# A change to a kernel

A Trainium2 kernel in raw Bass. Each change is traced through the code before it is run; then its result is given, and at the end why.

## The inputs

From the reference program:

~~~python
kernel_name = 'mk_early_fusion_d4_tok_img1024_r4_4bd99d'
~~~

The reference program's inputs, by name, type and shape:

~~~text
x: float32 [32, 3, 96, 96]
txt: float32 [32, 77, 256]
L0_tok_W: float32 [256, 768]
L0_tok_b: float32 [256]
L0_attn_Wq: float32 [256, 256]
L0_attn_bq: float32 [256]
L0_attn_Wk: float32 [256, 256]
L0_attn_bk: float32 [256]
L0_attn_Wv: float32 [256, 256]
L0_attn_bv: float32 [256]
L0_attn_Wo: float32 [256, 256]
L0_attn_bo: float32 [256]
L0_ffn_router_w: float32 [256, 16]
L0_ffn_router_b: float32 [16]
L0_ffn_w_gate: float32 [16, 256, 352]
L0_ffn_w_up: float32 [16, 256, 352]
L0_ffn_w_down: float32 [16, 352, 256]
L0_ffn_sw_gate: float32 [256, 352]
L0_ffn_sw_up: float32 [256, 352]
L0_ffn_sw_down: float32 [352, 256]
L1_attn_f_in_w: float32 [1024, 256]
L1_attn_f_conv_w: float32 [512, 4]
L1_attn_f_conv_b: float32 [512]
L1_attn_f_xproj_w: float32 [48, 512]
L1_attn_f_dt_w: float32 [512, 16]
L1_attn_f_dt_b: float32 [512]
L1_attn_f_A_log: float32 [512, 16]
L1_attn_f_D: float32 [512]
L1_attn_f_out_w: float32 [256, 512]
L1_attn_b_in_w: float32 [1024, 256]
L1_attn_b_conv_w: float32 [512, 4]
L1_attn_b_conv_b: float32 [512]
L1_attn_b_xproj_w: float32 [48, 512]
L1_attn_b_dt_w: float32 [512, 16]
L1_attn_b_dt_b: float32 [512]
L1_attn_b_A_log: float32 [512, 16]
L1_attn_b_D: float32 [512]
L1_attn_b_out_w: float32 [256, 512]
L1_ffn_fast_b: float32 [16, 16]
L1_ffn_w_fc: float32 [1024, 256]
L1_ffn_w_proj: float32 [256, 1024]
L1_ffn_u: float32 [1024, 16]
L1_ffn_v: float32 [16, 256]
L1_ffn_gate: float32 []
L2_attn_W_Q: float32 [256, 256]
L2_attn_W_K: float32 [256, 256]
L2_attn_W_V: float32 [256, 256]
L2_ffn_Wr: float32 [256, 8]
L2_ffn_br: float32 [8]
L2_ffn_W1: float32 [8, 256, 1024]
L2_ffn_b1: float32 [8, 1024]
L2_ffn_W2: float32 [8, 1024, 256]
L2_ffn_b2: float32 [8, 256]
L3_attn_time_decay: float32 [256]
L3_attn_time_first: float32 [256]
L3_attn_w_tk: float32 [256, 256]
L3_attn_w_tv: float32 [256, 256]
L3_attn_w_tr: float32 [256, 256]
L3_attn_w_ck: float32 [256, 1024]
L3_attn_w_cv: float32 [1024, 256]
L3_attn_w_cr: float32 [256, 256]
L3_attn_ln1_g: float32 [256]
L3_attn_ln1_b: float32 [256]
L3_attn_ln2_g: float32 [256]
L3_attn_ln2_b: float32 [256]
L3_attn_mix_k: float32 [1, 1, 256]
L3_attn_mix_v: float32 [1, 1, 256]
L3_attn_mix_r: float32 [1, 1, 256]
L3_attn_cmix_k: float32 [1, 1, 256]
L3_attn_cmix_r: float32 [1, 1, 256]
L3_ffn_w_q: float32 [2048, 256]
L3_ffn_keys: float32 [8, 64, 2, 128]
L3_ffn_expert_down: float32 [4096, 256]
L3_ffn_expert_up: float32 [4096, 256]
L3_ffn_norm_w: float32 [256]
~~~

## The kernel

This version passes the check below. Parts that the changes do not touch are left out, as marked.

~~~python
from collections import namedtuple
from contextlib import ExitStack
import numpy as np
import concourse.bass as bass
from concourse import mybir
F32 = mybir.dt.float32
BF16 = mybir.dt.bfloat16
U32 = mybir.dt.uint32
I32 = mybir.dt.int32
ALU = mybir.AluOpType
ACT = mybir.ActivationFunctionType
AX = mybir.AxisListType
P = 128
B = 32
# ... lines 15 to 17 left out
N = IMG + TXT
T = B * N
D = 256
DK = D // P
GB = 4
GT = GB * N
# ... lines 24 to 26 left out
EXP_LN = "natural_log_exp_and_others"
class Stage:
    def __init__(self, nc, name):
        self.nc, self.name, self.stack, self.sems = nc, name, ExitStack(), []
# ... lines 31 to 34 left out
    def sbuf(self, name, shape, dt=F32):
        return self.stack.enter_context(self.nc.sbuf_tensor(f"{self.name}_{name}", shape, dt))
    def psum(self, name, shape=(P, 512), dt=F32):
        return self.stack.enter_context(self.nc.psum_tensor(f"{self.name}_{name}", list(shape), dt))
    def sem(self, name):
        s = self.stack.enter_context(self.nc.semaphore(f"{self.name}_{name}"))
        self.sems.append(s)
        return s
    def clear(self, pool_dmas=False):
# ... lines 44 to 54 left out
        with self.nc.Block(no_gpsimd_drain=True) as block:
# ... lines 56 to 62 left out
    def __init__(self, st, mean_ps, var_ps, name="ln", width=GT, square=None, out=None):
# ... lines 64 to 80 left out
    def tensor_var(self, nc, pe, ones, at=1):
# ... lines 82 to 86 left out
    def scalar(self, nc, act, eps_col, at=1):
# ... lines 88 to 90 left out
    def scalar_root(self, nc, act, eps_col, at=1):
# ... lines 92 to 99 left out
    def vector_centre(self, nc, dve, x_all, at=1):
# ... lines 101 to 104 left out
    def vector_scale(self, nc, dve, at=1):
# ... lines 106 to 115 left out
            def _(pool):
                nc.gpsimd.memset(c["ones"][:, :], 1.0 / D).then_inc(done, 1)
                nc.gpsimd.memset(c["eps"][:, :], LN_EPS).then_inc(done, 1)
                nc.gpsimd.memset(c["ident"][:, :], 0.0).then_inc(zero_done, 1)
                pool.wait_ge(zero_done, 1)
                nc.gpsimd.affine_select(out=c["ident"][:, :], in_=c["ident"][:, :], compare_op=ALU.not_equal, fill=1.0,
                                        base=0, pattern=[[-1, P]], channel_multiplier=1).then_inc(done, 1)
                pool.wait_ge(done, 3)
        st.clear()
def tok_and_l0_attn(nc, h, c, h_text, patches, w_t, bias, wq, wk, wv, wo, biases, cos, sin, even):
    H, HD = 16, 16
    UNITS = GB * 4
    PAIRS = UNITS // 2
    ALL_PAIRS = GROUPS * PAIRS
    SWAPPED = [i ^ 1 for i in range(32)]
    LAG = 3
    with Stage(nc, "at0") as st:
# ... lines 133 to 138 left out
        ps = [st.psum(f"ps{i}") for i in range(8)]
# ... lines 140 to 160 left out
        CB = 8
# ... lines 162 to 169 left out
                def _(sp):
                    for i in range(B // CB):
                        sp.dma_start(px[:, :, i * CB * IMG:(i + 1) * CB * IMG], patches[:, :, i * CB * IMG:(i + 1) * CB * IMG])\
                            .then_inc(px_in[i], 16)
                    for x, src in (("wq", wq), ("wk", wk), ("wv", wv), ("wo", wo)):
                        sp.dma_start(W[x][:, :, :], src.rearrange("(k p) n -> p k n", p=P)).then_inc(w_in, 16)
                    sp.dma_start(bs[:, :, :], biases).then_inc(w_in, 16)
                    sp.dma_start(cs[:, :, :], cos).then_inc(w_in, 16)
                    sp.dma_start(sn[:, :, :], sin).then_inc(w_in, 16)
                    sp.dma_start(ev[:, :], even).then_inc(w_in, 16)
                    sp.wait_ge(w_in, 128)
                @block.tensor
                def _(pe):
                    pe.wait_ge(patch_w_in, 32)
                    for i in range(B // CB):
                        pe.wait_ge(px_in[i], 16)
                        for m in range(DK):
                            for k in range(KB):
                                mm = nc.tensor.matmul(ps[2 * i + m][:, 0:CB * IMG], w[:, k, m * P:(m + 1) * P],
                                                      px[:, k, i * CB * IMG:(i + 1) * CB * IMG], start=(k == 0), stop=(k == KB - 1))
                            mm.then_inc(mm_done, 1)
                @block.gpsimd
                def _(pool):
                    nc.gpsimd.memset(v[:, :, :, :, :, :, :], 0.0).then_inc(ones_set, 1)
# ... lines 194 to 208 left out
                def _(dve):
                    dve.wait_ge(w_in, 128)
                    nc.vector.tensor_scalar(evs[:, :], ev[:, :], -HD ** -0.5, None, ALU.mult).then_inc(scaled, 1)
# ... lines 212 to 217 left out
        with nc.Block(no_gpsimd_drain=True) as block:
# ... lines 219 to 515 left out
def l2_attn_and_ffn(nc, h, c, wq, wk, wv, wr, br, w1, b1, w2, b2, row_expert):
    MASKED = -1e30
    E = wr.shape[1]
    HID = w1.shape[3]
    HB = HID // P
# ... lines 521 to 523 left out
    with Stage(nc, "l2") as st:
        W = {x: st.sbuf(x, [P, DK, D]) for x in ("wq", "wk", "wv")}
        mask = st.sbuf("mask", [N, N])
        ps = [st.psum(f"ps{i}") for i in range(8)]
# ... lines 528 to 533 left out
        low = st.sbuf("low", [N, GB, N])
# ... lines 535 to 543 left out
        UP_BANK, DOWN_BANK = ps[0:4], ps[4:6]
# ... lines 545 to 574 left out
        with nc.Block() as block:
# ... lines 576 to 593 left out
            def _(pool):
                nc.gpsimd.memset(mask[:, :], 0.0).then_inc(zero, 1)
                pool.wait_ge(zero, 1)
                nc.gpsimd.affine_select(out=mask[:, :], in_=mask[:, :], compare_op=ALU.is_ge, fill=MASKED,
                                        base=0, pattern=[[-1, N]], channel_multiplier=1).then_inc(masked, 1)
                for g in range(GROUPS):
                    rows = slice(g * GB, (g + 1) * GB)
                    pool.wait_ge(s["best_done"], g + 1)
                    nc.gpsimd.dma_start(row_expert[rows, :], best[:, g % 2, 0:1]).then_inc(s["sent"], 16)
                    pool.wait_ge(s["sent"], 16 * (g + 1))
                    nc.gpsimd.dma_start(ids[0:1, rows], row_expert[rows, :].rearrange("b a -> a b")).then_inc(s["id_in"], 16)
                pool.wait_ge(s["id_in"], 16 * GROUPS)
# ... lines 606 to 631 left out
                        mm = nc.tensor.transpose(ps[S_BANK][0:N, b * N:(b + 1) * N], pr[:, b, :], c["ident"][0:N, 0:N])
# ... lines 633 to 808 left out
            def _(dve):
# ... lines 810 to 891 left out
                for r in range(B):
                    g, i = r // GB + AHEAD, r % GB
                    if g < GROUPS:
                        if i == 1:
                            centre(g)
                        if i == 2:
                            scale(g)
# ... lines 899 to 903 left out
                                                       in1=at, op0=ALU.add, op1=ALU.add).then_inc(s["res_done"], 1)
# ... lines 905 to 911 stand in the diff
    FB = [(f, min(P, F - f)) for f in range(0, F, P)]
    NF = len(FB)
    C = -(-5 * T * TOPK // (4 * E))
    STRIDE = slots_in.shape[0] // (E + 1)
# ... lines 916 to 921 left out
    with Stage(nc, "moe") as st:
        ps = [st.psum(f"ps{i}") for i in range(8)]
# ... lines 924 to 934 left out
        with Stage(nc, "rt") as sr:
# ... lines 936 to 947 left out
            with Stage(nc, "rn") as sn:
                LAG = 2
# ... lines 950 to 954 left out
                loaded, zeroed, mean_mm, centred_done, square_done, var_mm, log_done, rstd_done, normed_done = (
                    sn.sem(x) for x in ("loaded", "zeroed", "mean_mm", "centred_done", "square_done", "var_mm", "log_done", "rstd_done",
                                        "normed_done"))
                score_mm, score_done, turned, rows_done = (sn.sem(x) for x in ("score_mm", "score_done", "turned", "rows_done"))
                with nc.Block(no_gpsimd_drain=True) as block:
                    @block.sync
                    def _(sp):
                        sp.dma_start(w_r[:, :, :], router_w.rearrange("(k p) e -> p k e", p=P)).then_inc(loaded, 16)
                        sp.dma_start(b_r[:, :], router_b.to_broadcast([N, E])).then_inc(loaded, 16)
                        sp.dma_start(shared_gu[:, :, :, :], gate_up[E:E + 1, :, :, :, :].rearrange("e p k g f -> (e p) k g f"))\
                            .then_inc(shared_in, 16)
                        sp.dma_start(shared_dn[:, :, :], down[E:E + 1, :, :, :].rearrange("e p k n -> (e p) k n")).then_inc(shared_in, 16)
                        sp.wait_ge(zeroed, 1)
                        for e in range(E + 1):
                            sp.dma_start(slots_in[e * STRIDE:(e + 1) * STRIDE, :].rearrange("(a p) d -> p a d", p=P),
                                         zeros[:, :, :]).then_inc(filled, 16)
                        sp.wait_ge(loaded, 32)
                    @block.gpsimd
                    def _(pool):
                        nc.gpsimd.memset(zeros[:, :, :], 0.0).then_inc(zeroed, 1)
                        nc.gpsimd.memset(token_rows[:, :, :], 0.0).then_inc(zeroed, 1)
# ... lines 976 to 1066 left out
            with Stage(nc, "ch") as sc:
# ... lines 1068 to 1099 left out
                with nc.Block() as block:
                    @block.sync
                    def _(sp):
                        for e in range(2):
                            fetch_weights(sp, e, e, first_in)
                        sp.wait_ge(scattered, 16 * B * TOPK)
                        for e in range(2):
                            fetch_rows(sp, e, e, first_in)
                        sp.wait_ge(first_in, 2 * 64)
# ... lines 1109 to 1131 left out
                    def _(act):
                        act.wait_ge(step, 2)
                        nc.scalar.activation(ex[:, :, :], shifted[:, :, :], ACT.Exp).then_inc(counted, 1)
                        for i in range(HALVED):
                            act.wait_ge(half_mm, i + 1)
                            if i >= 2:
                                act.wait_ge(hid_done, NF * (i - 1))
                            for f, (_, fn) in enumerate(FB):
                                nc.scalar.activation(silu[0:fn, i % 2, f, :], half_bank(i, f, 0), ACT.Silu).then_inc(silu_done, 1)
# ... lines 1141 to 1176 left out
                    def _(dve):
# ... lines 1178 to 1235 left out
                        for k in range(TOPK):
# ... lines 1237 to 1249 left out
                            V.tensor_tensor(share[:, :, k], wk_[k][:, :], inside[k][:, :], ALU.mult).then_inc(spread_ready, 1)
# ... lines 1251 to 1258 left out
        with Stage(nc, "xp") as sx:
            xT = [sx.sbuf(f"xT{i}", [P, DK, C]) for i in range(2)]
            silu = sx.sbuf("silu", [P, 2, HALVES[0][1]])
            hid = [sx.sbuf(f"hid{i}", [P, NF, C]) for i in range(2)]
            rows_out = [sx.sbuf(f"rows_out{i}", [P, NT, D]) for i in range(2)]
            landed = [sx.sem(f"landed{i}") for i in range(2)]
            stored = [sx.sem(f"stored{i}") for i in range(2)]
            turned, xT_done, gate_mm, up_mm, silu_done, hid_done, down_mm, out_done = (
# ... lines 1267 to 1275 stand in the diff
                            fetch_weights(sp, e + 2, e % 2, landed[e % 2])
                            fetch_rows(sp, e + 2, e % 2, landed[e % 2])
                        sp.wait_ge(out_done, OUTS * (e + 1))
                        sp.dma_start(slots_out[e * C:e * C + FULL * P, :].rearrange("(a p) d -> p a d", p=P),
                                     rows_out[e % 2][:, 0:FULL, :]).then_inc(stored[e % 2], 16)
                        sp.dma_start(slots_out[e * C + FULL * P:e * C + FULL * P + LAST, :], rows_out[e % 2][0:LAST, FULL, :])\
# ... lines 1282 to 1285 left out
                def _(pe):
                    def turn(i):
# ... lines 1288 to 1291 left out
                        for t in range(NT):
                            for k in range(DK):
                                r = TILES[t][1]
# ... lines 1295 to 1304 stand in the diff
                                    pe.wait_ge(silu_done, u - 1)
                                for k in range(DK):
                                    mm = nc.tensor.matmul(ps[3 + u % 2][0:fn, 0:cn], w_gu[i % 2][:, k, 0, f0:f0 + fn],
# ... lines 1308 to 1313 left out
                                for k in range(DK):
                                    mm = nc.tensor.matmul(ps[5 + u % 2][0:fn, 0:cn], w_gu[i % 2][:, k, 1, f0:f0 + fn],
                                                          xT[i % 2][:, k, c0:c0 + cn], start=(k == 0), stop=(k == DK - 1))
# ... lines 1317 to 1322 stand in the diff
                            if t % 2 == 0 and (i or o == 2):
                                pe.wait_ge(out_done, OUTS * i + (0, 0, 1)[o])
                            for f, (f0, fn) in enumerate(FB):
                                mm = nc.tensor.matmul(ps[O_BANK[o]][0:r, (t % 2) * D:(t % 2 + 1) * D], hid[i % 2][0:fn, f, t0:t0 + r],
                                                      w_dn[i % 2][0:fn, f, :], start=(f == 0), stop=(f == NF - 1))
                            if t % 2 or t == NT - 1:
# ... lines 1329 to 1349 stand in the diff
                            (c0, cn), fn = HALVES[hf], FB[f][1]
                            dve.wait_ge(silu_done, u + 1)
# ... lines 1352 to 1357 stand in the diff
                            r = P if q < OUTS - 1 else LAST
# ... lines 1359 to 1362 left out
            sx.clear()
def mamba(nc, h, c, params, slots_out, share, from_slot):
    INNER = params[0]["in_t"].shape[1] // 2
    IB = INNER // P
    S = params[0]["a_log"].shape[2]
# ... lines 1368 to 1387 left out
    TOPK = share.shape[2]
# ... lines 1389 to 1391 left out
    with Stage(nc, "ssm_late") as sl, Stage(nc, "ssm_rows_in") as sg, Stage(nc, "ssm") as st:
# ... lines 1393 to 1402 left out
        through = [st.sbuf(f"through{d}", [P, IB, P]) for d in range(2)]
        one = st.sbuf("one", [P, 1])
        ps = [st.psum(f"ps{i}") for i in range(8)]
        Y_BANK, A_BANK, HS_BANK, XZ = ps[0:4], ps[4:6], ps[6], ps[7]
        norm = Norm(st, XZ, XZ)
        conv = st.sbuf("conv", [P, IB, GT])
        xc, z, step, du = ([st.sbuf(f"{x}{d}", [P, IB, GT]) for d in range(2)] for x in ("xc", "z", "step", "du"))
        dt_in = st.sbuf("dt_in", [R + 1, GT])
        bc_rows = st.sbuf("bc_rows", [BC, GT])
        mag = norm.square
        bc = st.sbuf("bc", [P, RING, 2, GT])
# ... lines 1414 to 1420 stand in the diff
                 "dt_mm", "mag_done", "ea_done", "sp_done", "step_done", "du_done",
                 "dA_done", "dbu_done", "scan_done", "hc_dve", "hc_pool", "y_dve", "y_pool", "starts_zero",
                 "yz_done", "o_mm", "res_done")
        s = {x: st.sem(x) for x in names}
# ... lines 1425 to 1430 left out
        def rows(ap):
# ... lines 1432 to 1491 left out
        def run(parts):
# ... lines 1493 to 1498 left out
            with nc.Block(no_gpsimd_drain=True) as block:
# ... lines 1500 to 1530 left out
                        nc.tensor.matmul(Y_BANK[j][:, 0:GT], c["ident"][:, :], hc[:, q % 2, j, :], start=False, stop=(n == S - 1))\
# ... lines 1532 to 1616 left out
                def _(act):
                    def decays(hf, i):
# ... lines 1619 to 1628 left out
                        nc.scalar.activation(rows(dA(i % 2))[:, :, lo:lo + N - 1],
                                             rows(step[hf.d][:, j, :])[:, :, lo:lo + N - 1], ACT.Exp,
                                             scale=decay[hf.d][:, j, n:n + 1]).then_inc(s["dA_done"], 1)
                    def beside(hf, i):
# ... lines 1633 to 1637 left out
                        if hf.norm_in is not None and i == RSTD:
# ... lines 1639 to 1641 left out
                            nc.scalar.activation(XZ[:, 0:GT], norm.log_var[:, :], ACT.Exp, scale=-0.5).then_inc(norm.rstd_ready, 1)
# ... lines 1643 to 1648 stand in the diff
                            m = Z_RAW.index(i)
                            act.wait_ge(s["z_mm"], IB * hf.fronts + m + 1)
                            if hf.out_cols is not None and m == 0:
                                act.wait_ge(s["yz_done"], IB * (hf.outs + 1))
                            nc.scalar.activation(z[f][:, m, :], XZ[:, 0:GT], ACT.Copy).then_inc(s["z_raw"], 1)
                        if i in SILU:
                            m0 = SILU.index(i) * IB // 2
                            if hf.front:
                                act.wait_ge(s["conv_step"], TAPS * (IB * hf.fronts + m0 + IB // 2))
                                nc.scalar.activation(xc[f][:, m0:m0 + IB // 2, :], conv[:, m0:m0 + IB // 2, :], ACT.Silu)\
                                    .then_inc(s["xc_done"], IB // 2)
# ... lines 1660 to 1750 left out
                def _(dve):
# ... lines 1752 to 1774 left out
                    def tap(hf, m, t):
                        f = 1 - hf.d
                        src, dst = rows(XZ[:, 0:GT]), rows(conv[:, m, :])
                        src, dst = ((src[:, :, 0:N - t], dst[:, :, t:N]) if f == 0 else
                                    (src[:, :, t:N], dst[:, :, 0:N - t]))
                        dve.wait_ge(s["conv_step"], TAPS * (IB * hf.fronts + m) + t)
                        nc.vector.scalar_tensor_tensor(out=dst, in0=src, scalar=conv_w[f][:, m, TAPS - 1 - t:TAPS - t],
                                                       in1=dst, op0=ALU.mult, op1=ALU.add).then_inc(s["conv_step"], 1)
                    def beside(hf, i):
# ... lines 1784 to 1786 left out
                        if hf.norm_in is not None and i == SCALE:
                            dve.wait_ge(norm.rstd_ready, hf.norms + 1)
                            nc.vector.tensor_tensor(norm.out[:, :, :], norm.centred[:, :, :],
                                                    XZ[:, 0:GT].unsqueeze(1).to_broadcast([P, DK, GT]), ALU.mult).then_inc(norm.ready, 1)
                        if hf.out_cols is not None and i in GATE:
                            j = GATES[GATE.index(i)]
                            if hf.r:
                                dve.wait_ge(s["y_pool"] if j < 2 else s["y_dve"], 2 * S * hf.r - 1 + j % 2)
# ... lines 1795 to 1800 stand in the diff
                            dve.wait_ge(s["o_mm"], DK * hf.outs + m + 1)
                            nc.vector.tensor_tensor(h[:, m, hf.out_cols], XZ[:, 0:GT], h[:, m, hf.out_cols], ALU.add)\
# ... lines 1803 to 1808 left out
                        if i in STEP:
                            m = STEP.index(i)
                            dve.wait_ge(s["sp_done"], IB * hf.fronts + m + 1)
                            nc.vector.scalar_tensor_tensor(out=step[f][:, m, :], in0=XZ[:, 0:GT], scalar=0.0,
                                                           in1=step[f][:, m, :], op0=ALU.max, op1=ALU.add).then_inc(s["step_done"], 1)
# ... lines 1814 to 1847 left out
                                    nc.vector.tensor_scalar(through[d][:, j, :], c["ident"][:, :], skip[d][:, j:j + 1], None, ALU.mult)\
# ... lines 1849 to 1853 left out
            st.clear()
# ... lines 1855 to 1857 left out
            halves.append((1, True, g + 1 < GROUPS, group_cols(g + 1) if g + 1 < GROUPS else None, group_cols(g)))
# ... lines 1859 to 1965 stand in the diff
        rest = st.sbuf("rest", [P, RING, GT])
        parts = st.sbuf("parts", [P, 2, HB, 3, GT], BF16)
        fc_done, relu_done, sq_done, first_done, rest_done, second_done, third_done, proj_done, res_done = (
            st.sem(x) for x in ("fc_done", "relu_done", "sq_done", "first_done", "rest_done", "second_done", "third_done",
# ... lines 1970 to 1975 left out
        with nc.Block(no_gpsimd_drain=True) as block:
            @block.tensor
            def _(pe):
# ... lines 1979 to 1988 left out
                def down(g, j):
# ... lines 1990 to 2050 left out
            def _(pool):
                for at in range(BLOCKS):
                    pool.wait_ge(second_done, at + 1)
                    nc.gpsimd.tensor_tensor(part(at, 2), rest[:, at % RING, :], part(at, 1), ALU.subtract).then_inc(third_done, 1)
# ... lines 2055 to 2089 left out
    HID = ck.shape[1]
    HB = HID // P
# ... lines 2092 to 2102 left out
        ps = [st.psum(f"ps{i}") for i in range(8)]
# ... lines 2104 to 2122 left out
        gate = st.sbuf("gate", [P, DK, GT])
# ... lines 2124 to 2135 left out
            def _(sp):
                sp.dma_start(col[:, :, :], cols).then_inc(s["loaded"], 16)
                for dst, src in ((W["wk"], wk), (W["wv"], wv), (W["wr"], wr)):
                    sp.dma_start(dst[:, :, :], src.rearrange("(k p) n -> p k n", p=P)).then_inc(s["loaded"], 16)
                for dst, src in ((W["cr"], cr), (w_ck, ck), (w_cv, cv)):
                    sp.dma_start(dst[:, :, :], src.rearrange("(k p) n -> p k n", p=P)).then_inc(late, 16)
                sp.wait_ge(s["loaded"], 64)
            @block.gpsimd
            def _(pool):
                nc.gpsimd.memset(eps_again[:, :], LN_EPS * LN_EPS)
                nc.gpsimd.memset(back[:, :, :, :], 0.0)
                nc.gpsimd.memset(kp[:, :, :, :, :], 0.0)
                nc.gpsimd.memset(PPp[:, :, :, :], FAR)
                nc.gpsimd.memset(AAp[:, :, :, :], 0.0)
                nc.gpsimd.memset(drift[:, :, :, :], 0.0).then_inc(s["set"], 1)
            @block.vector
            def _(dve):
                dve.wait_ge(s["loaded"], 64)
                nc.vector.tensor_scalar(rest[:, :, :], col[:, :, :], -1.0, 1.0, ALU.mult, ALU.add).then_inc(s["rested"], 1)
                nc.vector.tensor_scalar(first_neg[:, :], col[:, FIRST, :], -1.0, None, ALU.mult).then_inc(s["rested"], 1)
                dve.wait_ge(s["set"], 1)
                for k in range(DK):
                    nc.vector.tensor_scalar(drift[:, k, :, 1:N + 1], drift[:, k, :, 1:N + 1], col[:, DECAY, k:k + 1], None,
                                            ALU.add).then_inc(s["rested"], 1)
                nc.vector.memset(drift[:, :, :, 0:1], FAR).then_inc(s["rested"], 1)
            @block.scalar
            def _(act):
                nc.scalar.preload_act_table_set(EXP_LN)
# ... lines 2164 to 2170 left out
        with nc.Block(no_gpsimd_drain=True) as block:
# ... lines 2172 to 2365 left out
            def _(pool):
                for g in range(GROUPS):
                    for m in range(HB):
                        pool.wait_ge(s["relu_done"], HB * g + m + 1)
                        nc.gpsimd.tensor_tensor(act2[:, m, :], act2[:, m, :], act2[:, m, :], ALU.mult).then_inc(s["sq_done"], 1)
# ... lines 2371 to 2550 left out
def peer(nc, h, c, wq, keys_t, down_t, up, norm_w, out):
    HEADS, KEYS, TOP = keys_t.shape[1] // 2, keys_t.shape[2], 8
    CH = HEADS * TOP
    EB = KEYS // 2
    PB = 2
    PT = PB * N
    CHUNK = 512 // (PB * EB)
# ... lines 2558 to 2560 left out
    with Stage(nc, "peer_out") as so, Stage(nc, "peer") as st:
        out_sent = so.sem("out_sent")
        big_in = so.sem("big_in")
        ps = [st.psum(f"ps{i}") for i in range(8)]
        kq = st.sbuf("kq", [P, DK, SETS * KEYS])
        down = st.sbuf("down", [P, DK, EB, P])
        w_up = st.sbuf("up", [P, EB, D])
# ... lines 2568 to 2592 left out
        loaded, set_, kq_mm, kq_done = (st.sem(x) for x in ("loaded", "set", "kq_mm", "kq_done"))
# ... lines 2594 to 2602 left out
        at = st.sbuf("at", [N, PB, HEADS, TOP], U32)
# ... lines 2604 to 2617 left out
        HB = 3
# ... lines 2619 to 2681 left out
        LAG = 3
# ... lines 2683 to 2697 left out
                mm = nc.tensor.transpose(ps[7][:, i * N:(i + 1) * N], codes[:, i, :], c["ident"][0:N, 0:N])
            mm.then_inc(s["t_done"], 1)
        def steps(backs, fronts, afters):
            with nc.Block(no_gpsimd_drain=True) as block:
                @block.sync
                def _(sp):
                    sp.dma_start(w_q[:, :, :], wq.rearrange("(s p) d -> p s d", p=P)).then_inc(loaded, 16)
                    sp.dma_start(keys[:, :, :], keys_t).then_inc(loaded, 16)
                    sp.dma_start(nw[:, :], norm_w).then_inc(loaded, 16)
                    sp.dma_start(down[:, :, :, :], down_t).then_inc(big_in, 16)
                    sp.dma_start(w_up[:, :, :], up).then_inc(big_in, 16)
                    for k, back in enumerate(backs):
                        sp.wait_ge(s["res_done"], (k + 1) * DK)
                        sp.dma_start(out[:, :, back], h[:, :, back]).then_inc(out_sent, 16)
# ... lines 2712 to 2849 left out
                def _(dve):
# ... lines 2851 to 2865 left out
                    def weighted(k, ch):
                        t0, n = CHUNKS[ch]
                        at = k * NC + ch
                        shape = [P, n, 3, PB * EB // 2, 2]
# ... lines 2870 to 2909 left out
        after = lambda g: pair_cols(g) if g < STEPS else None
# ... lines 2911 to 2913 left out
            def _(sp):
                sp.wait_ge(out_sent, 16 * STEPS)
        so.clear()
def early_fusion(nc, a, out):
    with Stage(nc, "net") as st:
        h = st.sbuf("h", [P, DK, T])
        c = dict(ones=st.sbuf("ones", [P, P]), ident=st.sbuf("ident", [P, P]), eps=st.sbuf("eps", [P, 1]))
        slots_in = nc.dram_tensor("slots_in", [17 * 640, D], F32).ap()
# ... lines 2922 to 2934 stand in the diff
def feature_cols(v):
    return v.reshape(-1, P).T
def feature_blocks(w):
    return w.reshape(-1, P, w.shape[1]).transpose(1, 0, 2)
# ... lines 2939 to 2953 left out
def layout(I):
# ... lines 2955 to 2968 left out
    gate = np.concatenate([w("w_gate"), w("sw_gate")[None]])
    up = np.concatenate([w("w_up"), w("sw_up")[None]])
    down = np.concatenate([w("w_down"), w("sw_down")[None]])
    gate_up = np.stack([gate, up], 2).reshape(17, DK, P, 2, 352).transpose(0, 2, 1, 3, 4)
    padded = np.zeros((17, 3 * P, D), np.float32)
    padded[:, :352] = down
    out["moe"] = dict(router_w=w("router_w"), router_b=w("router_b").reshape(1, 16), gate_up=gate_up,
                      down=padded.reshape(17, 3, P, D).transpose(0, 2, 1, 3))
# ... lines 2977 to 2982 left out
    out["l1_ffn"] = dict(w_fc=w("w_fc"), w_proj=w("w_proj"), u_t=w("u").T, v=w("v"), fast_b=w("fast_b"),
                         gate=np.asarray(w("gate")).reshape(1, 1))
# ... lines 2985 to 2991 left out
    cols = np.stack([feature_cols(w(n).reshape(-1)) for n in
                     ("time_decay", "time_first", "ln1_g", "ln1_b", "ln2_g", "ln2_b", "mix_k", "mix_v", "mix_r", "cmix_k",
                      "cmix_r")], 1)
# ... lines 2995 to 3018 left out
~~~

## The check

Each version is built for the chip and then run in the instruction-level simulator with its race detector on. The run must end, and the outputs must be finite and agree with the reference within bounds. A version can fail by a data race, a semaphore race, a deadlock, NaN or inf, wrong values, a read of memory that it has not written, or a refusal by the build. The simulator fills memory that was never written with NaN and refuses most reads of bytes that still belong to an earlier tile.

## Change 1, to the kernel above

~~~diff
--- before.py
+++ after.py
@@ -905,7 +905,15 @@
                     if g < GROUPS and i == 3:
                         choose(g)
         st.clear(pool_dmas=True)
-def moe(nc, h, c, router_w, router_b, gate_up, down, slots_in, slots_out, share, from_slot):
+class L1Weights:
+    def __init__(self, st, w_fc, w_proj, u_t, v, fast_b, gate):
+        self.w_fc, self.w_proj, self.u_t, self.v, self.fast_b, self.gate = w_fc, w_proj, u_t, v, fast_b, gate
+        self.HID, self.RANK = w_fc.shape[0], v.shape[0]
+        self.HB = self.HID // P
+        self.wfcT = st.sbuf("wfcT", [P, DK, self.HID])
+        self.wprojT = st.sbuf("wprojT", [P, self.HB, D], BF16)
+        self.size_proj = st.sbuf("size_proj_col", [P, DK])
+def moe(nc, h, c, router_w, router_b, gate_up, down, slots_in, slots_out, share, from_slot, l1):
     E = router_w.shape[1]
     TOPK = 2
     F = gate_up.shape[4]
@@ -1267,9 +1275,33 @@
                 sx.sem(x) for x in ("turned", "xT_done", "gate_mm", "up_mm", "silu_done", "hid_done", "down_mm", "out_done"))
             O_BANK = (7, 5, 7)
             OUTS = len(O_BANK)
+            HB, HID, RANK, CHUNK = l1.HB, l1.HID, l1.RANK, 2 * P
+            w_up, up_size = sx.sbuf("w_up", [P, HB, D]), sx.sbuf("up_size", [P, HB, D])
+            w_down, down_size = sx.sbuf("w_down", [P, DK, HID]), sx.sbuf("down_size", [P, DK, HID])
+            up_sign, down_sign = sx.sbuf("up_sign", [P, HB, D]), sx.sbuf("down_sign", [P, DK, HID])
+            uT, vs, fb = sx.sbuf("uT", [RANK, HID]), sx.sbuf("vs", [RANK, D]), sx.sbuf("fb", [RANK, RANK])
+            gt, low = sx.sbuf("gt", [RANK, 1]), sx.sbuf("low", [RANK, HID])
+            up_mag, up_limit, down_limit = sx.sbuf("up_mag", [P, HB]), sx.sbuf("up_limit", [P, HB]), sx.sbuf("down_limit", [P, DK])
+            matrices_in, sized, signed, limits, rounded, scaled, turned_in, copied = (
+                sx.sem(x) for x in ("matrices_in", "sized", "signed", "limits", "rounded", "scaled", "turned_in", "copied"))
+            low_in = sx.sem("low_in")
+            TURN_OUT = slice(CHUNK, 2 * CHUNK)
+            LOW_STEPS, UP_STEPS, DOWN_STEPS = HID // CHUNK, HB, HB
+            FIRST_TURN = 4
+            def quarter(w, i):
+                return w[:, :, :].rearrange("p a b -> p (a b)")[:, i * 2 * CHUNK:(i + 1) * 2 * CHUNK]
+            def turn_step(i, at):
+                step = 2 * (i - FIRST_TURN) + at
+                return step if 0 <= step < LOW_STEPS + UP_STEPS + DOWN_STEPS else None
             with nc.Block(no_gpsimd_drain=True) as block:
                 @block.sync
                 def _(sp):
+                    sp.dma_start(w_up[:, :, :], l1.w_fc.rearrange("(m p) d -> p m d", p=P)).then_inc(matrices_in, 16)
+                    sp.dma_start(w_down[:, :, :], l1.w_proj.rearrange("(m p) d -> p m d", p=P)).then_inc(matrices_in, 16)
+                    sp.dma_start(uT[:, :], l1.u_t).then_inc(low_in, 16)
+                    sp.dma_start(vs[:, :], l1.v).then_inc(low_in, 16)
+                    sp.dma_start(fb[:, :], l1.fast_b).then_inc(low_in, 16)
+                    sp.dma_start(gt[:, :], l1.gate.to_broadcast([RANK, 1])).then_inc(low_in, 16)
                     for e in range(E):
                         if e + 2 < E:
                             sp.wait_ge(down_mm, OUTS * (e + 1))
@@ -1295,10 +1327,36 @@
                                 dst = ps[k][:, t * P:(t + 1) * P] if t < FULL else ps[2][:, k * LAST:(k + 1) * LAST]
                                 mm = nc.tensor.transpose(dst, rows_in[i % 2][0:r, t, k * P:(k + 1) * P], c["ident"][0:r, 0:r])
                         mm.then_inc(turned, 1)
+                    def turn_weights(step):
+                        if step is None:
+                            return
+                        bank = ps[2][:, TURN_OUT]
+                        if step:
+                            pe.wait_ge(copied, step)
+                        if step < LOW_STEPS:
+                            if step == 0:
+                                pe.wait_ge(low_in, 64)
+                            mm = nc.tensor.matmul(bank[0:RANK, :], fb[:, :], uT[:, step * CHUNK:(step + 1) * CHUNK], start=True, stop=True)
+                        elif step < LOW_STEPS + UP_STEPS:
+                            k, q = (step - LOW_STEPS) // 4, (step - LOW_STEPS) % 4
+                            pe.wait_ge(scaled, 2 * q + 2)
+                            nc.tensor.matmul(bank[:, :], vs[:, k * P:(k + 1) * P], low[:, q * CHUNK:(q + 1) * CHUNK],
+                                             start=True, stop=False, skip_group_check=True)
+                            for j in range(2):
+                                mm = nc.tensor.matmul(bank[:, j * P:(j + 1) * P], w_up[:, 2 * q + j, k * P:(k + 1) * P],
+                                                      c["ident"][:, :], start=False, stop=True, skip_group_check=True)
+                        else:
+                            kb = step - LOW_STEPS - UP_STEPS
+                            pe.wait_ge(rounded, HB + 4)
+                            for j in range(DK):
+                                mm = nc.tensor.transpose(bank[:, j * P:(j + 1) * P], down_size[:, j, kb * P:(kb + 1) * P], c["ident"][:, :])
+                        mm.then_inc(turned_in, 1)
                     turn(0)
                     for i in range(E):
                         pe.wait_ge(xT_done, 3 * i + 3)
                         for hf, (c0, cn) in enumerate(HALVES):
+                            if hf == 1:
+                                turn_weights(turn_step(i, 0))
                             for f, (f0, fn) in enumerate(FB):
                                 u = (i * 2 + hf) * NF + f
                                 if u >= 2:
@@ -1317,6 +1375,7 @@
                                 mm.then_inc(up_mm, 1)
                         if i + 1 < E:
                             turn(i + 1)
+                        turn_weights(turn_step(i, 1))
                         pe.wait_ge(hid_done, (i + 1) * 2 * NF)
                         for t, (t0, r) in enumerate(TILES):
                             o = t // 2
@@ -1329,21 +1388,86 @@
                                 mm.then_inc(down_mm, 1)
                 @block.scalar
                 def _(act):
+                    def weigh(t):
+                        if t < 8:
+                            if t % 4 == 0:
+                                act.wait_ge(matrices_in, 32)
+                            w, to = (w_up, up_size) if t < 4 else (w_down, down_size)
+                            nc.scalar.activation(quarter(to, t % 4), quarter(w, t % 4), ACT.Abs).then_inc(sized, 1)
+                        elif t < 16:
+                            w, to = (w_up, up_sign) if t < 12 else (w_down, down_sign)
+                            nc.scalar.activation(quarter(to, t % 4), quarter(w, t % 4), ACT.Sign).then_inc(signed, 1)
+                        elif t < 16 + HB:
+                            m = t - 16
+                            act.wait_ge(rounded, m + 1)
+                            nc.scalar.activation(w_up[:, m, :], up_size[:, m, :], ACT.Copy, scale=up_mag[:, m:m + 1]).then_inc(scaled, 1)
+                    def copy_turned(step):
+                        if step is None:
+                            return
+                        bank = ps[2][:, TURN_OUT]
+                        act.wait_ge(turned_in, step + 1)
+                        if step < LOW_STEPS:
+                            nc.scalar.activation(low[:, step * CHUNK:(step + 1) * CHUNK], bank[0:RANK, :], ACT.Copy, scale=gt[:, 0:1])\
+                                .then_inc(copied, 1)
+                        elif step < LOW_STEPS + UP_STEPS:
+                            k, q = (step - LOW_STEPS) // 4, (step - LOW_STEPS) % 4
+                            nc.scalar.activation(l1.wfcT[:, k, q * CHUNK:(q + 1) * CHUNK], bank[:, :], ACT.Copy).then_inc(copied, 1)
+                        else:
+                            nc.scalar.activation(l1.wprojT[:, step - LOW_STEPS - UP_STEPS, :], bank[:, :], ACT.Copy).then_inc(copied, 1)
                     for i in range(E):
                         act.wait_ge(turned, i + 1)
                         for k in range(DK):
                             nc.scalar.activation(xT[i % 2][:, k, 0:FULL * P], ps[k][:, :], ACT.Copy).then_inc(xT_done, 1)
                         nc.scalar.activation(xT[i % 2][:, :, FULL * P:C], ps[2][:, 0:DK * LAST].rearrange("p (k r) -> p k r", k=DK),
                                              ACT.Copy).then_inc(xT_done, 1)
+                        copy_turned(turn_step(i - 1, 1))
                         for u in range(2 * NF * i, 2 * NF * (i + 1)):
                             hf, f = u // NF % 2, u % NF
                             cn, fn = HALVES[hf][1], FB[f][1]
+                            if u % (2 * NF) == NF:
+                                copy_turned(turn_step(i, 0))
                             act.wait_ge(gate_mm, u + 1)
                             if u >= 2:
                                 act.wait_ge(hid_done, u - 1)
                             nc.scalar.activation(silu[0:fn, u % 2, 0:cn], ps[3 + u % 2][0:fn, 0:cn], ACT.Silu).then_inc(silu_done, 1)
+                            weigh(u)
                 @block.vector
                 def _(dve):
+                    V = nc.vector
+                    def limit(t):
+                        if 2 <= t < 6:
+                            q = t - 2
+                            dve.wait_ge(sized, q + 1)
+                            V.tensor_reduce(up_limit[:, 2 * q:2 * q + 2], up_size[:, 2 * q:2 * q + 2, :], AX.X, ALU.add).then_inc(limits, 1)
+                        elif t == 6:
+                            dve.wait_ge(limits, 4)
+                            V.tensor_scalar(up_mag[:, :], up_limit[:, :], 1.0 / D, 1e-5, ALU.mult, ALU.max).then_inc(limits, 1)
+                        elif t == 7:
+                            dve.wait_ge(limits, 5)
+                            V.tensor_scalar(up_limit[:, :], up_mag[:, :], 0.5, None, ALU.mult).then_inc(limits, 1)
+                        elif 8 <= t < 8 + HB:
+                            m = t - 8
+                            dve.wait_ge(limits, 6)
+                            dve.wait_ge(signed, m // 2 + 1)
+                            V.scalar_tensor_tensor(out=up_size[:, m, :], in0=up_size[:, m, :], scalar=up_limit[:, m:m + 1],
+                                                   in1=up_sign[:, m, :], op0=ALU.is_gt, op1=ALU.mult).then_inc(rounded, 1)
+                        elif 16 <= t < 18:
+                            m = t - 16
+                            dve.wait_ge(sized, 8)
+                            V.tensor_reduce(down_limit[:, m:m + 1], down_size[:, m:m + 1, :], AX.X, ALU.add).then_inc(limits, 1)
+                        elif t == 18:
+                            dve.wait_ge(limits, 8)
+                            V.tensor_scalar(l1.size_proj[:, :], down_limit[:, :], 1.0 / HID, 1e-5, ALU.mult, ALU.max).then_inc(limits, 1)
+                        elif t == 19:
+                            dve.wait_ge(limits, 9)
+                            V.tensor_scalar(down_limit[:, :], l1.size_proj[:, :], 0.5, None, ALU.mult).then_inc(limits, 1)
+                        elif 20 <= t < 24:
+                            q = t - 20
+                            m = q // 2
+                            dve.wait_ge(limits, 10)
+                            dve.wait_ge(signed, 8)
+                            V.scalar_tensor_tensor(out=quarter(down_size, q), in0=quarter(down_size, q), scalar=down_limit[:, m:m + 1],
+                                                   in1=quarter(down_sign, q), op0=ALU.is_gt, op1=ALU.mult).then_inc(rounded, 1)
                     for i in range(E):
                         for u in range(2 * NF * i, 2 * NF * (i + 1)):
                             hf, f = u // NF % 2, u % NF
@@ -1352,6 +1476,7 @@
                             dve.wait_ge(up_mm, u + 1)
                             nc.vector.tensor_tensor(hid[i % 2][0:fn, f, c0:c0 + cn], silu[0:fn, u % 2, 0:cn],
                                                     ps[5 + u % 2][0:fn, 0:cn], ALU.mult).then_inc(hid_done, 1)
+                            limit(u)
                         if i >= 2:
                             dve.wait_ge(stored[i % 2], 32 * (i // 2))
                         for q in range(OUTS):
@@ -1414,7 +1539,7 @@
         dBu = st.sbuf("dBu", [P, 2, IB, GT])
         hs = st.sbuf("hs", [P, 2, 2, GT])
         hc = st.sbuf("hc", [P, 2, IB, GT])
-        yz = st.sbuf("yz", [P, IB, GT])
+        yz = conv
         landed = [st.sem(f"landed{i}") for i in range(RING)]
         names = ("w_loaded", "zeros", "expd", "decay_done", "through_done",
                  "x_mm", "z_mm", "conv_step", "z_raw", "xc_done", "z_done", "xp_done", "rows_done", "row_sent",
@@ -1643,6 +1768,8 @@
                         if hf.front and i in TAP:
                             m = TAP.index(i)
                             act.wait_ge(s["x_mm"], IB * hf.fronts + m + 1)
+                            if hf.out_cols is not None:
+                                act.wait_ge(s["o_mm"], DK * (hf.outs + 1))
                             nc.scalar.activation(conv[:, m, :], XZ[:, 0:GT], ACT.Identity, bias=conv_b[f][:, m:m + 1],
                                                  scale=conv_w[f][:, m, TAPS - 1:TAPS]).then_inc(s["conv_step"], 1)
                         if hf.front and i in Z_RAW:
@@ -1795,6 +1922,7 @@
                                 dve.wait_ge(s["z_done"], IB * hf.r)
                             if hf.outs:
                                 dve.wait_ge(s["o_mm"], DK * hf.outs)
+                            dve.wait_ge(s["xc_done"], IB * hf.fronts)
                             nc.vector.tensor_tensor(yz[:, j, :], Y_BANK[j][:, 0:GT], z[f][:, j, :], ALU.mult).then_inc(s["yz_done"], 1)
                         if hf.out_cols is not None and i in RES:
                             m = RES.index(i)
@@ -1859,107 +1987,10 @@
         run([(1, False, True, group_cols(0), None)] + halves + [(0, False, False, None, group_cols(GROUPS - 1))])
         sl.clear()
         sg.clear(pool_dmas=True)
-def l1_ffn(nc, h, c, w_fc, w_proj, u_t, v, fast_b, gate):
-    HID, RANK = w_fc.shape[0], v.shape[0]
-    HB = HID // P
+def l1_ffn(nc, h, c, l1):
+    HB, wfcT, wprojT, size_proj = l1.HB, l1.wfcT, l1.wprojT, l1.size_proj
     with Stage(nc, "l1f") as st:
         ps = [st.psum(f"ps{i}") for i in range(8)]
-        wfcT = st.sbuf("wfcT", [P, DK, HID])
-        wprojT = st.sbuf("wprojT", [P, HB, D], BF16)
-        size_proj = st.sbuf("size_proj_col", [P, DK])
-        with Stage(nc, "l1w") as sw:
-            raw = {"fc": sw.sbuf("raw_fc", [P, HB, D]), "proj": sw.sbuf("raw_proj", [P, DK, HID])}
-            mag = {"fc": sw.sbuf("mag_fc", [P, HB]), "proj": size_proj}
-            size = {"fc": sw.sbuf("size_fc", [P, HB, D]), "proj": sw.sbuf("size_proj", [P, DK, HID])}
-            sign = {"fc": sw.sbuf("sign_fc", [P, HB, D]), "proj": sw.sbuf("sign_proj", [P, DK, HID])}
-            uT = sw.sbuf("uT", [RANK, HID])
-            vs = sw.sbuf("vs", [RANK, D])
-            fb = sw.sbuf("fb", [RANK, RANK])
-            gt = sw.sbuf("gt", [RANK, 1])
-            low = sw.sbuf("low", [RANK, HID])
-            thr = {"fc": sw.sbuf("thr_fc", [P, HB]), "proj": sw.sbuf("thr_proj", [P, DK])}
-            fc_loaded, proj_loaded, loaded, sized, signed, step, rounded, low_mm, low_ready, tern, turned, copied = (
-                sw.sem(x) for x in ("fc_loaded", "proj_loaded", "loaded", "sized", "signed", "step", "rounded", "low_mm", "low_ready",
-                                    "tern", "turned", "copied"))
-            with nc.Block() as block:
-                @block.sync
-                def _(sp):
-                    sp.dma_start(raw["fc"][:, :, :], w_fc.rearrange("(m p) d -> p m d", p=P)).then_inc(fc_loaded, 16)
-                    sp.dma_start(raw["proj"][:, :, :], w_proj.rearrange("(m p) d -> p m d", p=P)).then_inc(proj_loaded, 16)
-                    sp.dma_start(uT[:, :], u_t).then_inc(loaded, 16)
-                    sp.dma_start(vs[:, :], v).then_inc(loaded, 16)
-                    sp.dma_start(fb[:, :], fast_b).then_inc(loaded, 16)
-                    sp.dma_start(gt[:, :], gate.to_broadcast([RANK, 1])).then_inc(loaded, 16)
-                @block.vector
-                def _(dve):
-                    for i, (w, rows, cols) in enumerate((("fc", HB, D), ("proj", DK, HID))):
-                        dve.wait_ge(sized, i + 1)
-                        nc.vector.tensor_reduce(thr[w][:, :], size[w][:, :, :], AX.X, ALU.add).then_inc(step, 1)
-                        dve.wait_ge(step, 3 * i + 1)
-                        nc.vector.tensor_scalar(mag[w][:, :], thr[w][:, :], 1.0 / cols, 1e-5, ALU.mult, ALU.max)\
-                            .then_inc(step, 1)
-                        dve.wait_ge(step, 3 * i + 2)
-                        nc.vector.tensor_scalar(thr[w][:, :], mag[w][:, :], 0.5, None, ALU.mult).then_inc(step, 1)
-                        dve.wait_ge(step, 3 * i + 3)
-                        dve.wait_ge(signed, i + 1)
-                        for m in range(rows):
-                            nc.vector.scalar_tensor_tensor(out=size[w][:, m, :], in0=size[w][:, m, :], scalar=thr[w][:, m:m + 1],
-                                                           in1=sign[w][:, m, :], op0=ALU.is_gt, op1=ALU.mult).then_inc(rounded, 1)
-                @block.scalar
-                def _(act):
-                    nc.scalar.preload_act_table_set(EXP_LN)
-                    for w, rows, arrived in (("fc", HB, fc_loaded), ("proj", DK, proj_loaded)):
-                        act.wait_ge(arrived, 16)
-                        nc.scalar.activation(size[w][:, :, :], raw[w][:, :, :], ACT.Abs).then_inc(sized, 1)
-                        nc.scalar.activation(sign[w][:, :, :], raw[w][:, :, :], ACT.Sign).then_inc(signed, 1)
-                    act.wait_ge(loaded, 64)
-                    for j in range(2):
-                        act.wait_ge(low_mm, j + 1)
-                        nc.scalar.activation(low[:, j * 512:(j + 1) * 512], ps[j][0:RANK, :], ACT.Copy, scale=gt[:, 0:1])\
-                            .then_inc(low_ready, 1)
-                    for i in range(HB + DK * HB // 4):
-                        if i == 0:
-                            for m in range(HB):
-                                act.wait_ge(rounded, m + 1)
-                                nc.scalar.activation(raw["fc"][:, m, :], size["fc"][:, m, :], ACT.Copy, scale=mag["fc"][:, m:m + 1])\
-                                    .then_inc(tern, 1)
-                        act.wait_ge(turned, i + 1)
-                        bank = ps[2 + i % 6]
-                        if i < HB:
-                            dst = wfcT[:, i // 4, (i % 4) * 256:(i % 4) * 256 + 256]
-                            nc.scalar.activation(dst, bank[:, 0:256], ACT.Copy).then_inc(copied, 1)
-                        else:
-                            m = i - HB
-                            nc.scalar.activation(wprojT[:, 2 * m:2 * m + 2, :].rearrange("p a d -> p (a d)"),
-                                                 bank[:, :], ACT.Copy).then_inc(copied, 1)
-                @block.tensor
-                def _(pe):
-                    pe.wait_ge(loaded, 64)
-                    for j in range(2):
-                        nc.tensor.matmul(ps[j][0:RANK, :], fb[:, :], uT[:, j * 512:(j + 1) * 512],
-                                         start=True, stop=True).then_inc(low_mm, 1)
-                    pe.wait_ge(low_ready, 2)
-                    for i in range(HB):
-                        if i >= 6:
-                            pe.wait_ge(copied, i - 5)
-                        k, q = i // 4, i % 4
-                        nc.tensor.matmul(ps[2 + i % 6][:, 0:2 * P], vs[:, k * P:(k + 1) * P], low[:, 2 * q * P:(2 * q + 2) * P],
-                                         start=True, stop=False, skip_group_check=True)
-                        if k == 0:
-                            pe.wait_ge(tern, 2 * q + 2)
-                        for j in range(2):
-                            mm = nc.tensor.matmul(ps[2 + i % 6][:, j * P:(j + 1) * P], raw["fc"][:, 2 * q + j, k * P:(k + 1) * P],
-                                                  c["ident"][:, :], start=False, stop=True, skip_group_check=True)
-                        mm.then_inc(turned, 1)
-                    pe.wait_ge(rounded, HB + DK)
-                    for i in range(HB, HB + DK * HB // 4):
-                        pe.wait_ge(copied, i - 5)
-                        for j in range(4):
-                            kb, m = 2 * (i - HB) + j // 2, j % 2
-                            mm = nc.tensor.transpose(ps[2 + i % 6][:, j * P:(j + 1) * P], size["proj"][:, m, kb * P:(kb + 1) * P],
-                                                     c["ident"][:, :])
-                        mm.then_inc(turned, 1)
-            sw.clear()
         norm = Norm(st, ps[0], ps[1])
         RING = 4
         relu = st.sbuf("relu", [P, 2, GT])
@@ -2922,13 +2953,15 @@
         slots_out = nc.dram_tensor("slots_out", [16 * 565, D], F32).ap()
         row_expert = nc.dram_tensor("row_expert", [B, 1], U32).ap()
         constants(nc, c)
-        tok_and_l0_attn(nc, h, c, **a["tok"], **a["l0_attn"])
-        with Stage(nc, "chosen") as kept:
-            share = kept.sbuf("share", [N, B, 2])
-            from_slot = kept.sbuf("from_slot", [P, B, 2], U32)
-            moe(nc, h, c, slots_in=slots_in, slots_out=slots_out, share=share, from_slot=from_slot, **a["moe"])
-            mamba(nc, h, c, [a["mamba_f"], a["mamba_b"]], slots_out=slots_out, share=share, from_slot=from_slot)
-        l1_ffn(nc, h, c, **a["l1_ffn"])
+        with Stage(nc, "l1k") as kept_l1:
+            l1 = L1Weights(kept_l1, **a["l1_ffn"])
+            tok_and_l0_attn(nc, h, c, **a["tok"], **a["l0_attn"])
+            with Stage(nc, "chosen") as kept:
+                share = kept.sbuf("share", [N, B, 2])
+                from_slot = kept.sbuf("from_slot", [P, B, 2], U32)
+                moe(nc, h, c, slots_in=slots_in, slots_out=slots_out, share=share, from_slot=from_slot, l1=l1, **a["moe"])
+                mamba(nc, h, c, [a["mamba_f"], a["mamba_b"]], slots_out=slots_out, share=share, from_slot=from_slot)
+            l1_ffn(nc, h, c, l1)
         l2_attn_and_ffn(nc, h, c, row_expert=row_expert, **a["l2_attn"], **a["l2_ffn"])
         rwkv(nc, h, c, **a["rwkv"])
         peer(nc, h, c, out=out, **a["peer"])
~~~

### Trace

1. Hunks in order.
 - `L1Weights`: `wfcT`, `wprojT` (BF16) and `size_proj` now live from `tok_and_l0_attn` through `l1_ffn`.
 - "xp" stage: new SBUF tensors, nine semaphores, `TURN_OUT` = ps[2] columns 256..511, `quarter`, `turn_step`, and six DMAs.
 - PE: `turn_weights` at the start of half 1 and after `turn(i + 1)`.
 - ACT: `weigh(u)` and `copy_turned`. DVE: `limit(u)`.
 - mamba: `yz = conv`, with waits on `o_mm` (ACT) and `xc_done` (DVE).
 - `l1_ffn`: the "l1w" stage is removed. The caller is rewired.

2. Numbers. `slots_out` has 16*565 rows, so C = 565, FULL = 4, LAST = 53 and NT = 5. F = 352 gives NF = 3, so each expert has six u values, and u runs 0..95. The removed code used two 512-column pieces, so HID = 1024 and HB = 8. CHUNK = 256; LOW/UP/DOWN steps are 4/8/8. `turn_step` gives step 0 at i = 4 and step 19 at i = 13, at = 1; ACT copies that one at i = 14. All 20 steps fit in 16 experts.

3. Weighing. At u = 0 ACT waits `matrices_in` 32, which is both matrix DMAs in full. Abs runs at t = 0..7 (`sized` = 8) and Sign at 8..15 (`signed` = 8). DVE at t = 2..5 waits `sized` 1..4, then `limits` 4, 5, 6 follow at t = 6 and 7. A quarter is 512 elements, two m rows of 256, matching `2 * q:2 * q + 2`. At t = 8+m DVE waits `signed` m//2+1; for m = 7 that is 4, already given at u = 11. ACT at 16+m waits `rounded` m+1, given at u = 8+m. No cycle is seen: `weigh(u)` follows silu u, and `limit(u)` needs nothing from a later expert.

4. Down side. DVE at t = 16, 17 waits `sized` 8 and raises `limits` to 8. t = 18 gives 9 and t = 19 gives 10; t = 20..23 wait 10 and `signed` 8, raising `rounded` to 12. PE asks for HB + 4 = 12, so it agrees. `m = q // 2` is right, since a 1024-wide row holds two quarters.

5. Is `w_up` overwritten while still read? Its Abs and Sign reads are earlier on ACT, and the scaling that overwrites it waits `rounded` m+1, which DVE raises only after its wait on `signed` m//2+1. PE reads it from step 4 (i = 6) after `scaled` 2q+2, at most 8. Closed.

6. Low-rank inputs. PE waits `low_in` 64, all four DMAs. ACT reads `gt` only after `turned_in` 1, which follows that wait. Step 4 has `pe.wait_ge(copied, 4)`, so all of `low` is written. The layouts of `wfcT` (k, q*256) and `wprojT` (block kb, two 128-column transposes) equal the removed code's.

7. Accumulation bits. The `start=True` matmul clears bits over all of ps[2] in its quadrants, while columns 0..105 hold transposes not yet copied. The Trainium skill's PSUM page says only bits are cleared, not data, and nothing accumulates onto those columns. The two `start=False` matmuls follow their opener directly. Values are safe.

8. Bank sharing at `at` = 0, i = 4. PE has passed `xT_done` 15, so ACT's read of `ps[2][:, 0:DK * LAST]` is over. ACT copies step 0 before silu 27. PE's later gate matmul u = 29 waits `silu_done` 28, which silu 27 supplies after the FIFO copy. Hence `turn(5)`, writing ps[2] again, follows that copy. Ordered.

9. Bank sharing at `at` = 1, i = 4. PE issues `turn(5)`, whose last transpose raises `turned` to 6, then `turn_weights(1)`. Its waits are `pe.wait_ge(copied, 1)`, satisfied before, and nothing else for a LOW step. It writes ps[2] columns 256..511 on partitions 0..RANK-1. ACT at i = 5 waits `turned` 6, copies ps[0] and ps[1], then reads ps[2] columns 0..105 on all partitions. What keeps the PE write and this ACT read apart? ACT's wait names `turned`, raised before the write. PE does not wait `xT_done` 18 until the next expert. `turned_in` 2 is waited only in `copy_turned`, after the xT copies. No edge exists either way.

10. Do disjoint columns excuse it? The PSUM page says that TensorE writing and ScalarE reading one bank × quadrant at once collide, disjoint columns included, and that the guard must be by bank. Two 512-column copies stand before the ACT read, so usual timing may separate them, but duration is not an order. The pattern repeats at i = 4..13; in UP steps three matmuls are exposed, in DOWN steps two transposes.

11. Mamba alias. DVE's gate writes `yz` after `xc_done` of all earlier fronts, so earlier `conv` contents have been read. ACT's first tap write waits `o_mm` DK*(outs+1), so this half's `yz` has been read. Could this wait be circular through XZ? Index lists TAP, GATE and RES and the PE's order are left out, so this stays open. That a following half without `out_cols` comes after one whose taps already waited is assumed here, not shown.

12. Space and removed waits. Persistent growth is 8192 + 4096 + 8 = 12,296 bytes per partition, and mamba gives back one `[P, IB, GT]` tensor. The stage totals cannot be formed. In `l1_ffn`, `size_proj` and both weights are written in an earlier block that ends before use. The removed table preload only concerned timing. `sx.clear()` meets both new DMA semaphores fully waited (32 and 64).

13. Weighing. Counts, layouts and values agree, and no deadlock appears in the printed lines. The open fault is step 9: a PE write and an ACT read of bank ps[2] that no semaphore orders. It is expected to be reported as a bank conflict, first at expert 4's second weight step. The main doubt is whether disjoint columns separated by timing are flagged; the unseen mamba schedule and the space totals are lesser doubts.

Verdict before the run: it fails with a data race (chance of passing: 42 in 100).

### Result

The version failed with a data race.

~~~text
PsumBankConflict: PSUM bank conflict (core 0): Activation READ(moe_ps2) and the earlier PE WRITE(moe_ps2) both use PSUM bank 2, partitions 0-31, and nothing orders them: the earlier instruction is PE instruction #2212 and engine Activation is only synchronized with PE instructions through #2211.
Prior Instruction I-7003 :  PE Matmult wait:S[xp_copied]>=1 out=[dt.float32@moe_ps2_set+256:[[512, 16], [1, 256]]] in=[dt.float32@xp_uT_set+256:[[1024, 16], [1, 256]], dt.float32@xp_fb_set:[[16, 16], [1, 16]]] start_tensor_calc=True stop_tensor_calc=True tile_size=(32, 32) tile_position=(0, 0)  update:S[xp_turned_in]++1
Current Instruction I-8017 : ACT Activation out=[dt.float32@xp_xT1_set+512:[[1130, 128], [565, 2], [1, 53]]] in=[dt.float32@moe_ps2_set:[[512, 128], [1, 106]], 0, 1, 0] func=ActivationFunctionType.Copy  update:S[xp_xT_done]++1
~~~

## Trying a fix

Step 9 found this: PE's write to `moe_ps2_set+256` (#2212, step 1) follows the `turned` transpose #2211, the last one Activation's `xT_done` read waits for. PE must wait for that read; issuing the weights before `turn(i + 1)` would expose ACT's later copy instead.

~~~diff
--- before.py
+++ after.py
@@ -1376,4 +1376,6 @@
                         if i + 1 < E:
                             turn(i + 1)
+                        if turn_step(i, 1) is not None:
+                            pe.wait_ge(xT_done, 3 * i + 6)
                         turn_weights(turn_step(i, 1))
                         pe.wait_ge(hid_done, (i + 1) * 2 * NF)
~~~

Count `3 * i + 6` includes all three xT copies of expert i + 1, so every second weight step, i = 4 to 13, starts after ACT has left ps[2]. ACT reaches those copies with only `turned` i + 2, already issued, so no cycle arises, and the next expert waits for the same count. The remaining risk is a hidden fault in mamba, where `yz = conv` adds waits amid left-out scheduling, or in the space totals. Chance of passing: 80 in 100.

The patched version passed the check.

The run confirms the fault cured, though no chip ran the patched version. PE gives up overlapping ACT's xT copies with the weight step and the down matmuls behind it. "would expose ACT's later copy" is false: `turned` would then cover the weight write, and the next weight step waits `copied`. "with only `turned` i + 2" is false too: expert i's silus first wait `gate_mm` and `hid_done`, without a cycle.

## Why change 1 failed

The rule is in the Trainium skill's PSUM page: a TensorE write and a ScalarE read of one bank × quadrant collide even at disjoint columns, with an error and mostly wrong data for the reader. Before the change `turned` and `xT_done` kept PE and ACT apart on ps[2] in both directions. A chip would be harmed whenever the two overlap; how often they would is not run.

The trace in hindsight. The forecast was right. Step 9 decided it by naming the pair and the missing edge; step 10 supplied the bank rule.

Step 8's count for the first weight step holds: silu 27 gives `silu_done` 28, which PE needs before gate u = 29.

The result settles that disjoint columns are flagged. The pass of the patched version, which keeps the mamba lines and all the new tensors, closes the doubts of steps 11 and 12 about circular waits and space, in the build and simulator only. Step 11's remark that a half without `out_cols` "comes after one whose taps already waited" rested on left-out lines.

To carry over. When new PE work is placed in the free columns of a PSUM bank after the matmul that signals a reader of that bank, check that the reader's wait covers the new write too, or that the write waits for the read, because the guard must be per bank × quadrant.
